# A change to a kernel

A Trainium2 kernel in Tile. Each change is traced through the code before it is run; then its result is given, and at the end why.

## The reference

~~~python
import numpy as np
import jax
import jax.numpy as jnp
def _softmax(x, axis=-1):
    return jax.nn.softmax(x, axis=axis)
def _gelu(x):
    return jax.nn.gelu(x, approximate=True)
def _silu(x):
    return jax.nn.silu(x)
def _sigmoid(x):
    return jax.nn.sigmoid(x)
def _layernorm(x, axis=-1, eps=1e-05):
    m = jnp.mean(x, axis=axis, keepdims=True)
    v = jnp.var(x, axis=axis, keepdims=True)
    return (x - m) / jnp.sqrt(v + eps)
def _scatter_add(tgt, idx, src, axis=0):
    return tgt.at[idx].add(src)
def _segment_sum(src, seg, n):
    return jax.ops.segment_sum(src, seg, n)
kernel_name = 'mk_xattn_ffn_d1_seqx_r4_c1189e'
def setup_inputs(seed: int=0):
    np.random.seed(seed)
    _w = jnp.asarray
    def _rec_inputs():
        import jax
        import jax.numpy as jnp
        _rk = jax.random.key(seed)
        x = -0.0003929 + 0.9999 * jax.random.normal(jax.random.fold_in(_rk, 1), (16, 112, 256), jnp.float32)
        _lenS = 112 - jax.random.randint(jax.random.fold_in(_rk, 7), (16,), 0, max(1, 112 // 4) + 1, jnp.int32)
        _lenS2 = 375 - jax.random.randint(jax.random.fold_in(_rk, 8), (16,), 0, max(1, 375 // 4) + 1, jnp.int32)
        _ctx_1024P = jax.random.normal(jax.random.fold_in(_rk, 11), (16, 16, 256), jnp.float32)
        _ctx_1024c = jax.random.dirichlet(jax.random.fold_in(_rk, 511), 0.3 * jnp.ones((16,), jnp.float32), (16, 375))
        _ctx_1024t = jnp.einsum('bsk,bkd->bsd', _ctx_1024c, _ctx_1024P)
        _ctx_1024t = _ctx_1024t * jax.lax.rsqrt(jnp.mean(jnp.square(_ctx_1024t)) + 1e-12) * 0.953939
        ctx_1024 = 2.81802e-05 + 1.00001 * (_ctx_1024t + 0.3 * jax.random.normal(jax.random.fold_in(_rk, 611), (16, 375, 256), jnp.float32))
        return (x, ctx_1024)
    x, ctx_1024 = _rec_inputs()
    def _L0_xattn_setup():
        import jax, jax.numpy as jnp
        import numpy as np
        DIM = 256
        B, TQ, TK = (8, 512, 512)
        key = jax.random.key(seed)
        ks = jax.random.split(key, 8)
        s = 1.0 / np.sqrt(DIM)
        return {'texto': jax.random.normal(ks[0], (B, TQ, DIM), dtype=jnp.float32), 'imagen': jax.random.normal(ks[1], (B, TK, DIM), dtype=jnp.float32), 'Wq': jax.random.normal(ks[2], (DIM, DIM), dtype=jnp.float32) * s, 'bq': jnp.zeros((DIM,), dtype=jnp.float32), 'Wk': jax.random.normal(ks[3], (DIM, DIM), dtype=jnp.float32) * s, 'bk': jnp.zeros((DIM,), dtype=jnp.float32), 'Wv': jax.random.normal(ks[4], (DIM, DIM), dtype=jnp.float32) * s, 'bv': jnp.zeros((DIM,), dtype=jnp.float32)}
    _L0_xattn_all = _L0_xattn_setup()
    _L0_xattn_in = {k: v for k, v in _L0_xattn_all.items() if k in ('Wq', 'bq', 'Wk', 'bk', 'Wv', 'bv')}
    del _L0_xattn_all
    def _L0_ffn_setup():
        import jax, jax.numpy as jnp
        import numpy as np
        B, S, H = (2, 256, 256)
        E, F = (8, 1024)
        GATE_TEMP = 0.1
        key = jax.random.key(seed)
        ks = jax.random.split(key, 6)
        s_h = 1.0 / np.sqrt(H)
        s_f = 1.0 / np.sqrt(F)
        return {'hidden_states': jax.random.normal(ks[0], (B, S, H), dtype=jnp.float32), 'w_router': jax.random.normal(ks[1], (H, E), dtype=jnp.float32) * s_h, 'w_gating': jax.random.normal(ks[2], (H, E), dtype=jnp.float32) * s_h, 'w_gate': jax.random.normal(ks[3], (E, H, F), dtype=jnp.float32) * s_h, 'w_up': jax.random.normal(ks[4], (E, H, F), dtype=jnp.float32) * s_h, 'w_down': jax.random.normal(ks[5], (E, F, H), dtype=jnp.float32) * s_f}
    _L0_ffn_all = _L0_ffn_setup()
    _L0_ffn_in = {k: v for k, v in _L0_ffn_all.items() if k in ('w_router', 'w_gating', 'w_gate', 'w_up', 'w_down')}
    del _L0_ffn_all
    return {'x': x, 'ctx_1024': ctx_1024, 'L0_xattn_Wq': _L0_xattn_in['Wq'], 'L0_xattn_bq': _L0_xattn_in['bq'], 'L0_xattn_Wk': _L0_xattn_in['Wk'], 'L0_xattn_bk': _L0_xattn_in['bk'], 'L0_xattn_Wv': _L0_xattn_in['Wv'], 'L0_xattn_bv': _L0_xattn_in['bv'], 'L0_ffn_w_router': _L0_ffn_in['w_router'], 'L0_ffn_w_gating': _L0_ffn_in['w_gating'], 'L0_ffn_w_gate': _L0_ffn_in['w_gate'], 'L0_ffn_w_up': _L0_ffn_in['w_up'], 'L0_ffn_w_down': _L0_ffn_in['w_down']}
def reference(x, ctx_1024, L0_xattn_Wq, L0_xattn_bq, L0_xattn_Wk, L0_xattn_bk, L0_xattn_Wv, L0_xattn_bv, L0_ffn_w_router, L0_ffn_w_gating, L0_ffn_w_gate, L0_ffn_w_up, L0_ffn_w_down):
    import jax
    import jax.numpy as jnp
    def _L0_xattn_ref(texto, imagen, Wq, bq, Wk, bk, Wv, bv):
        import jax, jax.numpy as jnp
        import numpy as np
        DIM = 256
        B, TQ, TK = (8, 512, 512)
        q = texto @ Wq + bq
        k = imagen @ Wk + bk
        v = imagen @ Wv + bv
        scale = 1.0 / jnp.sqrt(jnp.asarray(texto.shape[-1], dtype=q.dtype))
        scores = jnp.einsum('bqd,bkd->bqk', q, k) * scale
        attn = jax.nn.softmax(scores, axis=-1)
        return jnp.einsum('bqk,bkd->bqd', attn, v)
    def _L0_ffn_ref(hidden_states, w_router, w_gating, w_gate, w_up, w_down):
        import jax, jax.numpy as jnp
        import numpy as np
        B, S, H = (2, 256, 256)
        E, F = (8, 1024)
        GATE_TEMP = 0.1
        x = hidden_states
        router_probs = jax.nn.softmax(jnp.einsum('bsh,he->bse', x, w_router), axis=-1)
        gate_weights = jax.nn.softmax(jnp.einsum('bsh,he->bse', x, w_gating) / GATE_TEMP, axis=-1)
        g = jnp.einsum('bsh,ehf->ebsf', x, w_gate)
        u = jnp.einsum('bsh,ehf->ebsf', x, w_up)
        h = jax.nn.silu(g) * u
        expert_out = jnp.einsum('ebsf,efh->ebsh', h, w_down)
        cw = router_probs * gate_weights
        cw = cw / (jnp.sum(cw, axis=-1, keepdims=True) + 1e-09)
        out = jnp.einsum('ebsh,bse->bsh', expert_out, cw)
        return out
    x = x + _L0_xattn_ref(_layernorm(x, axis=-1), ctx_1024, L0_xattn_Wq, L0_xattn_bq, L0_xattn_Wk, L0_xattn_bk, L0_xattn_Wv, L0_xattn_bv)
    x = x + _L0_ffn_ref(_layernorm(x, axis=-1), L0_ffn_w_router, L0_ffn_w_gating, L0_ffn_w_gate, L0_ffn_w_up, L0_ffn_w_down)
    return x
_drawn_inputs = setup_inputs
def setup_inputs(seed=0):
    import zlib
    import numpy as np
    out = dict(_drawn_inputs(seed))
    spreads = {'L0_xattn_bq': (0.0, 0.312), 'L0_xattn_bk': (0.0, 0.8), 'L0_xattn_bv': (0.0, 0.1)}
    factors = {}
    for name, (base, spread) in spreads.items():
        noise = np.random.default_rng([zlib.crc32(name.encode()), seed]).standard_normal(out[name].shape)
        drawn = base * np.exp(spread * noise) if base else spread * noise
        out[name] = jnp.asarray(drawn.astype(out[name].dtype))
    for name, factor in factors.items():
        out[name] = (out[name] * factor).astype(out[name].dtype)
    return out
~~~

## The kernel

This version passes the check below.

~~~python
from contextlib import ExitStack
import concourse.bass as bass
import concourse.tile as tile
from concourse import mybir
from concourse.masks import make_identity
from concourse._compat import with_exitstack
F32 = mybir.dt.float32
FR = mybir.dt.float32r
AF = mybir.ActivationFunctionType
ALU = mybir.AluOpType
ET = mybir.EngineType
AX = mybir.AxisListType
PSUM = bass.MemoryType.PSUM
X_A11, X_A12, X_A22, X_S1, X_S2, X_S3, X_S4 = range(7)
W_B11, W_B22, W_B21, W_T1, W_T2, W_T3, W_T4 = range(7)
PROD = {
    1: (X_A11, W_B11),
    2: (X_A12, W_B21),
    3: (X_S4, W_B22),
    4: (X_A22, W_T4),
    5: (X_S1, W_T1),
    6: (X_S2, W_T2),
    7: (X_S3, W_T3),
}
@with_exitstack
def kernel_body(
    ctx: ExitStack,
    tc: tile.TileContext,
    x: bass.AP,
    cx: bass.AP,
    Wq: bass.AP,
    bq: bass.AP,
    Wk: bass.AP,
    bk: bass.AP,
    Wv: bass.AP,
    bv: bass.AP,
    w_router: bass.AP,
    w_gating: bass.AP,
    w_gate: bass.AP,
    w_up: bass.AP,
    w_down: bass.AP,
    out: bass.AP,
):
    nc = tc.nc
    P = 128
    B, TQ, D = x.shape
    TK = cx.shape[1]
    E, _, FF = w_gate.shape
    KC = D // P
    NJ = FF // (2 * P)
    NT = B * TQ
    KT = 125
    NK = TK // KT
    G = 4
    GT = G * TQ
    NH = 2
    HT = NT // NH
    HB = B // NH
    N = HT // 2
    NTT = HT // P
    SCALE = 1.0 / 16.0
    EPS = 1e-5
    out_f = out.rearrange("b t d -> (b t) d")
    cpool = ctx.enter_context(tc.tile_pool(name="const", bufs=1))
    fpool = ctx.enter_context(tc.tile_pool(name="ffn", bufs=2))
    apool = ctx.enter_context(tc.tile_pool(name="attn", bufs=2))
    spool = ctx.enter_context(tc.tile_pool(name="small", bufs=3))
    pspool = ctx.enter_context(tc.tile_pool(name="ps", bufs=1, space=PSUM))
    def f(t):
        return t.bitcast(F32)
    def psum(tag, name):
        return pspool.tile([P, 512], F32, tag=tag, name=name)
    TAGS_ALL = ["a", "A", "B", "C", "D0", "D1", "D2", "D3"]
    tags = {"list": TAGS_ALL, "n": 0}
    def psa(shape, name):
        t = psum(tags["list"][tags["n"] % len(tags["list"])], name)
        tags["n"] += 1
        n = 1
        for s in shape[1:]:
            n *= s
        v = t[: shape[0], :n]
        if len(shape) == 3:
            v = v.rearrange("p (a b) -> p a b", a=shape[1])
        return v
    ident = cpool.tile([P, P], F32, name="ident")
    make_identity(nc, ident)
    nhalf = cpool.tile([P, G], F32, name="nhalf")
    nc.vector.memset(nhalf, -0.5)
    warm = cpool.tile([P, G], F32, name="warm")
    nc.scalar.activation(warm, nhalf, AF.Exp)
    xs_hi = [cpool.tile([P, N], FR, name=f"xs_hi{i}") for i in range(7)]
    xs_lo = [cpool.tile([P, N], FR, name=f"xs_lo{i}") for i in range(7)]
    x1T = cpool.tile([P, KC, HT], F32, name="x1T")
    acc = [cpool.tile([P, D], F32, name=f"acc{t}") for t in range(NT // P)]
    cw = cpool.tile([P, NT // P, E], F32, name="cw")
    wv_sb = cpool.tile([P, KC, D], F32, name="wv_sb")
    m_sb = cpool.tile([P, KC, D], F32, name="m_sb")
    r_sb = cpool.tile([P, KC], F32, name="r_sb")
    bv_b = cpool.tile([P, D], F32, name="bv_b")
    v_b = cpool.tile([P, D], F32, name="v_b")
    bqk_b = cpool.tile([P, 1], F32, name="bqk_b")
    wr = cpool.tile([P, KC, 2 * E], F32, name="wr")
    xg = {}
    ctxs = {}
    def load_x(g):
        t = apool.tile([TQ, G, D], F32, tag="xg", name=f"xg{g}", bufs=3)
        nc.sync.dma_start(t, x[g * G : (g + 1) * G].rearrange("b t d -> t b d"))
        xg[g] = t
    def load_ctx(b, pool=apool, tag="ctx", bufs=2):
        t = pool.tile([KT, NK, D], F32, tag=tag, name=f"ctx{b}", bufs=bufs)
        nc.sync.dma_start(t, cx[b].rearrange("(c p) d -> p c d", p=KT))
        ctxs[b] = t
    wn = fpool.tile([P, 2, KC, D], F32, tag="hhi", name="wn", bufs=4)
    wT = fpool.tile([P, 2, KC, D], F32, tag="hlo", name="wT", bufs=4)
    bk_c = spool.tile([P, KC], F32, tag="bk_c", name="bk_c", bufs=1)
    b_b = fpool.tile([P, 2, D], F32, tag="dhi", name="b_b", bufs=2)
    bkb = cpool.tile([P, KC, P], F32, name="bkb")
    def load_weights():
        nc.scalar.dma_start(wn[:, 0], Wq.rearrange("(c p) d -> p c d", p=P))
        nc.sync.dma_start(wn[:, 1], Wk.rearrange("(c p) d -> p c d", p=P))
        with nc.allow_non_contiguous_dma(reason="bias columns"):
            nc.scalar.dma_start(bk_c, bk.rearrange("(c p) -> p c", p=P))
        for i, b in enumerate((bq, bk)):
            nc.scalar.dma_start(
                b_b[:, i], b.rearrange("(o d) -> o d", o=1).to_broadcast([P, D])
            )
        nc.scalar.dma_start(bv_b, bv.rearrange("(o d) -> o d", o=1).to_broadcast([P, D]))
        nc.scalar.dma_start(wv_sb, Wv.rearrange("(c p) d -> p c d", p=P))
        nc.scalar.dma_start(wr[:, :, :E], w_router.rearrange("(c p) e -> p c e", p=P))
        nc.scalar.dma_start(wr[:, :, E:], w_gating.rearrange("(c p) e -> p c e", p=P))
    def turn_weights():
        for s in range(2):
            for j in range(KC):
                ps = psa([P, D], f"ps_w{s}{j}")
                for i in range(KC):
                    nc.tensor.transpose(
                        ps[:, i * P : (i + 1) * P], wn[:, s, i, j * P : (j + 1) * P], ident
                    )
                nc.scalar.copy(wT[:, s, j, :], ps)
    def join_weights():
        for i in range(KC):
            ps = psa([P, D], f"ps_m{i}")
            for j in range(KC):
                nc.tensor.matmul(
                    ps, wT[:, 0, j, i * P : (i + 1) * P], wT[:, 1, j, :],
                    start=(j == 0), stop=(j == KC - 1),
                )
            nc.scalar.copy(m_sb[:, i, :], ps)
    def join_biases():
        junk = apool.tile([P, D], F32, tag="junk", name="junkb", bufs=1)
        for i in range(KC):
            nc.vector.tensor_tensor_reduce(
                out=junk, in0=wn[:, 1, i, :], in1=b_b[:, 0], scale=1.0, scalar=0.0,
                op0=ALU.mult, op1=ALU.add, accum_out=r_sb[:, i : i + 1],
            )
        nc.vector.tensor_tensor_reduce(
            out=junk, in0=b_b[:, 1], in1=b_b[:, 0], scale=1.0, scalar=0.0,
            op0=ALU.mult, op1=ALU.add, accum_out=bqk_b,
        )
        ps = psa([P, D], "ps_vb")
        for j in range(KC):
            nc.tensor.matmul(
                ps, bkb[:, j, :], wT[:, 0, j, :], start=(j == 0), stop=(j == KC - 1)
            )
        nc.vector.tensor_copy(v_b, ps)
    qkT = {}
    cs = {}
    def attn_group(g):
        xt = xg[g]
        st = spool.tile([TQ, G, nc.vector.BN_STATS_DIM], F32, tag="st4", name=f"sta{g}", bufs=2)
        mv = spool.tile([TQ, G, nc.vector.BN_AGGR_DIM], F32, tag="mv4", name=f"mva{g}", bufs=2)
        rs = spool.tile([TQ, G], F32, tag="rs4", name=f"rsa{g}", bufs=2)
        for i in range(G):
            if i % 2 == 0:
                yield "rest", 1
            nc.vector.bn_stats(st[:, i, :], xt[:, i, :])
            nc.vector.bn_aggr(mv[:, i, :], st[:, i, :])
        nc.vector.tensor_scalar_add(rs, mv[:, :, 1], EPS)
        nc.gpsimd.tensor_tensor(rs, rs, nhalf[:TQ, :G], op=ALU.pow)
        xn = apool.tile([TQ, G, D], F32, tag="xn", name=f"xn{g}", bufs=1)
        for i in range(G):
            if i % 2 == 0:
                yield "rest", 1
            nc.vector.tensor_scalar(
                xn[:, i, :], xt[:, i, :], mv[:, i, 0:1], rs[:, i : i + 1],
                op0=ALU.subtract, op1=ALU.mult,
            )
            nc.gpsimd.tensor_add(xt[:, i, :], xt[:, i, :], bv_b[:TQ])
        xnT = apool.tile([P, KC, GT], F32, tag="xnT", name=f"xnT{g}", bufs=1)
        c = spool.tile([TQ, G], F32, tag="c", name=f"c{g}", bufs=2)
        junk = apool.tile([TQ, D], F32, tag="junk", name=f"junk{g}", bufs=1)
        for k in range(KC):
            yield "end", None
            ps = psa([P, GT], f"ps_xT{g}_{k}")
            for i in range(G):
                nc.tensor.transpose(
                    ps[:, i * TQ : (i + 1) * TQ], xn[:, i, k * P : (k + 1) * P], ident[:TQ, :TQ]
                )
            nc.scalar.copy(xnT[:, k, :], ps)
        qk = apool.tile([P, KC, GT], F32, tag="qkT", name=f"qkT{g}")
        for m in range(KC):
            yield "end", None
            ps = psa([P, GT], f"ps_qk{g}_{m}")
            for k in range(KC):
                nc.tensor.matmul(
                    ps, m_sb[:, k, m * P : (m + 1) * P], xnT[:, k, :],
                    start=(k == 0), stop=(k == KC - 1),
                )
            nc.scalar.activation(qk[:, m, :], ps, AF.Identity, bias=r_sb[:, m : m + 1])
            for i in range(2 * m, 2 * m + 2):
                nc.vector.tensor_tensor_reduce(
                    out=junk, in0=xn[:, i, :], in1=v_b[:TQ], scale=1.0, scalar=0.0,
                    op0=ALU.mult, op1=ALU.add, accum_out=c[:, i : i + 1],
                )
        nc.vector.tensor_scalar(c, c, bqk_b[:TQ], None, op0=ALU.add)
        cs[g] = c
        qkT[g] = qk
    def attn_batch(b, spread):
        g, i = divmod(b, G)
        ct = ctxs[b]
        if spread:
            t = apool.tile([P, KC, TK], F32, tag="ctT", name=f"ctT{b}", bufs=1)
            ctT = [t[:, k, :] for k in range(KC)]
        else:
            ctT = [tmp("s", f"ctT{b}_{k}", 11)[:, :TK] for k in range(KC)]
        for k in range(KC):
            yield (("end", 1), ("mid", 0))[k]
            ps = psa([P, TK], f"ps_cT{b}_{k}")
            for c in range(NK):
                nc.tensor.transpose(
                    ps[:, c * KT : (c + 1) * KT], ct[:, c, k * P : (k + 1) * P], ident[:KT, :KT]
                )
            if k == 0 or spread:
                nc.scalar.copy(ctT[k], ps)
            else:
                nc.vector.tensor_copy(ctT[k], ps)
        yield "end", 0
        while g not in qkT:
            yield "end", 0
        sc = psa([TQ, TK], f"ps_s{b}")
        for k in range(KC):
            nc.tensor.matmul(
                sc, qkT[g][:, k, i * TQ : (i + 1) * TQ], ctT[k],
                start=(k == 0), stop=(k == KC - 1),
            )
        if spread:
            yield "head", 1
        mx = spool.tile([TQ, 1], F32, tag="mx", name=f"mx{b}")
        nc.vector.reduce_max(mx, sc, axis=AX.X)
        cb = cs[g][:, i : i + 1]
        nc.vector.tensor_scalar(mx, mx, cb, None, op0=ALU.add)
        nb = spool.tile([TQ, 1], F32, tag="nb", name=f"nb{b}")
        nc.vector.tensor_scalar(nb, cb, mx, SCALE, op0=ALU.subtract, op1=ALU.mult)
        yield "act", 1
        p = apool.tile([TQ, TK], F32, tag="p", name=f"p{b}")
        l = spool.tile([TQ, 1], F32, tag="l", name=f"l{b}")
        nc.scalar.activation(p, sc, AF.Exp, bias=nb, scale=SCALE, accum_out=l)
        if spread:
            nc.scalar.activation(warm, nhalf, AF.Silu)
        yield "end", 1
        pT = apool.tile([KT, NK, TQ], F32, tag="pT", name=f"pT{b}")
        ps = psa([KT, NK, TQ], f"ps_pT{b}")
        for c in range(NK):
            nc.tensor.transpose(ps[:, c, :], p[:, c * KT : (c + 1) * KT], ident[:TQ, :TQ])
        if spread:
            yield "act", 0
        nc.scalar.copy(pT, ps)
        rl = spool.tile([TQ, 1], F32, tag="rl", name=f"rl{b}")
        nc.vector.reciprocal(rl, l)
        yield "mid", 0
        aT = apool.tile([P, KC, TQ], F32, tag="aT", name=f"aT{b}", bufs=2)
        ps = psa([P, KC, TQ], f"ps_aT{b}")
        for k in range(KC):
            for c in range(NK):
                nc.tensor.matmul(
                    ps[:, k, :], ct[:, c, k * P : (k + 1) * P], pT[:, c, :],
                    start=(c == 0), stop=(c == NK - 1),
                )
        nc.scalar.copy(aT, ps)
        yield "end", 1
        po = psa([TQ, D], f"ps_o{b}")
        for k in range(KC):
            nc.tensor.matmul(po, aT[:, k, :], wv_sb[:, k, :], start=(k == 0), stop=(k == KC - 1))
        if spread:
            yield "rest", 0
        x1 = apool.tile([TQ, D], F32, tag="x1", name=f"x1_{b}", bufs=2)
        nc.vector.scalar_tensor_tensor(
            x1, po, rl, xg[g][:, i, :], op0=ALU.mult, op1=ALU.add
        )
        t0 = b * TQ
        while t0 < (b + 1) * TQ:
            tt, p0 = divmod(t0, P)
            n = min(P - p0, (b + 1) * TQ - t0)
            nc.sync.dma_start(acc[tt][p0 : p0 + n, :], x1[t0 - b * TQ : t0 - b * TQ + n, :])
            t0 += n
        st = spool.tile([TQ, nc.vector.BN_STATS_DIM], F32, tag="st1", name=f"stb{b}")
        mv = spool.tile([TQ, nc.vector.BN_AGGR_DIM], F32, tag="mv1", name=f"mvb{b}")
        nc.vector.bn_stats(st, x1)
        nc.vector.bn_aggr(mv, st)
        rs = spool.tile([TQ, 1], F32, tag="rs1", name=f"rsb{b}")
        nc.vector.tensor_scalar_add(rs, mv[:, 1:2], EPS)
        nc.gpsimd.tensor_tensor(rs, rs, nhalf[:TQ, :1], op=ALU.pow)
        yield "tail", 0
        x1n = apool.tile([TQ, D], F32, tag="x1n", name=f"x1n{b}", bufs=2)
        nc.vector.tensor_scalar(x1n, x1, mv[:, 0:1], rs, op0=ALU.subtract, op1=ALU.mult)
        yield "mid", 1
        ps = psa([P, KC, TQ], f"ps_x1T{b}")
        for k in range(KC):
            nc.tensor.transpose(ps[:, k, :], x1n[:, k * P : (k + 1) * P], ident[:TQ, :TQ])
        cols = slice((b % HB) * TQ, (b % HB + 1) * TQ)
        nc.scalar.copy(x1T[:, :, cols], ps)
    def blocks_of_x(c0, c1):
        return [x1T[:, k, s * N + c0 : s * N + c1] for s in range(2) for k in range(KC)]
    def split_x(i, src, c0, c1, eng):
        nc.scalar.copy(xs_hi[i][:, c0:c1], src)
        eng.tensor_sub(xs_lo[i][:, c0:c1], src, f(xs_hi[i][:, c0:c1]))
    def logits(h, ps, j):
        for k in range(KC):
            nc.tensor.matmul(
                ps[:, j, :], x1T[:, k, j * P : (j + 1) * P], wr[:, k, :],
                start=(k == 0), stop=(k == KC - 1),
            )
    def route(h):
        yield "mid", 1
        ps = psa([P, NTT, 2 * E], f"ps_lg{h}")
        for j in range(NTT):
            logits(h, ps, j)
        yield "tail", 1
        lg = spool.tile([P, NTT, 2, E], F32, tag="lg", name=f"lg{h}", bufs=1)
        nc.vector.tensor_copy(lg, ps.rearrange("p j (s e) -> p j s e", s=2))
        mx = spool.tile([P, NTT, 2], F32, tag="lmx", name=f"lmx{h}", bufs=1)
        nc.vector.reduce_max(mx, lg, axis=AX.X)
        nc.vector.tensor_sub(lg, lg, mx.unsqueeze(3).to_broadcast([P, NTT, 2, E]))
        yield "act", 0
        nc.scalar.activation(lg[:, :, 0, :], lg[:, :, 0, :], AF.Exp)
        nc.scalar.activation(lg[:, :, 1, :], lg[:, :, 1, :], AF.Exp, scale=10.0)
        yield "rest", 1
        sm = spool.tile([P, NTT, 2], F32, tag="lsm", name=f"lsm{h}", bufs=1)
        nc.vector.reduce_sum(sm, lg, axis=AX.X)
        nc.vector.reciprocal(sm, sm)
        nc.vector.tensor_mul(lg, lg, sm.unsqueeze(3).to_broadcast([P, NTT, 2, E]))
        yield "rest", 1
        pr = spool.tile([P, NTT, E], F32, tag="lpr", name=f"lpr{h}", bufs=1)
        nc.vector.tensor_mul(pr, lg[:, :, 0, :], lg[:, :, 1, :])
        ps_ = spool.tile([P, NTT], F32, tag="lps", name=f"lps{h}", bufs=1)
        nc.vector.reduce_sum(ps_, pr, axis=AX.X)
        nc.vector.tensor_scalar_add(ps_, ps_, 1e-9)
        nc.vector.reciprocal(ps_, ps_)
        nc.vector.tensor_mul(
            cw[:, h * NTT : (h + 1) * NTT, :], pr, ps_.unsqueeze(2).to_broadcast([P, NTT, E])
        )
    steps = [(h, e, j, m) for h in range(NH) for e in range(E) for j in range(NJ) for m in range(2)]
    wts = {}
    wds = {}
    raws = {}
    def load_raw(n):
        if n >= len(steps) or n in raws:
            return
        h, e, j, m = steps[n]
        src = (w_gate, w_up)[m]
        fs = slice(2 * j * P, (2 * j + 2) * P)
        raw = fpool.tile([P, 4, P], F32, tag="raw", name=f"raw{n}", bufs=4)
        nc.sync.dma_start(
            raw.rearrange("p (k s) f -> p k (s f)", k=KC),
            src[e, :, fs].rearrange("(k p) f -> p k f", p=P),
        )
        rd = None
        if m == 1:
            rd = fpool.tile([P, 2, D], F32, tag="rawd", name=f"rawd{n}", bufs=2)
            nc.sync.dma_start(rd, w_down[e, fs, :].rearrange("(s p) d -> p s d", p=P))
        raws[n] = (raw, rd)
    def load_t(n):
        if n >= len(steps):
            return
        load_raw(n)
        raw = raws[n][0]
        b12, b11, b22, b21 = (raw[:, i, :] for i in range(4))
        tt = fpool.tile([P, 4, P], F32, tag="tt", name=f"tt{n}", bufs=2)
        t1, t2, t3, t4 = (tt[:, i, :] for i in range(4))
        nc.gpsimd.tensor_sub(t1, b12, b11)
        nc.gpsimd.tensor_sub(t3, b22, b12)
        nc.gpsimd.tensor_sub(t2, b22, t1)
        nc.gpsimd.tensor_sub(t4, b21, t2)
        hi = fpool.tile([P, 7, P], FR, tag="whi", name=f"whi{n}", bufs=3)
        lo = fpool.tile([P, 7, P], FR, tag="wlo", name=f"wlo{n}", bufs=3)
        wts[n] = (hi, lo)
        tts[n] = tt
    def wparts(n):
        return ((slice(0, 3), raws[n][0][:, 1:4]), (slice(3, 7), tts[n]))
    def load_hi(n, part):
        if n < len(steps):
            d, w = wparts(n)[part]
            nc.scalar.copy(wts[n][0][:, d], w)
    def load_lo(n):
        if n < len(steps) and n not in ready:
            ready.add(n)
            for d, w in wparts(n):
                nc.gpsimd.tensor_sub(wts[n][1][:, d], w, f(wts[n][0][:, d]))
    ready = set()
    tts = {}
    def load_d(n):
        rd = raws[n][1]
        dhi = fpool.tile([P, 2, D], FR, tag="dhi", name=f"dhi{n}", bufs=2)
        dlo = fpool.tile([P, 2, D], FR, tag="dlo", name=f"dlo{n}", bufs=2)
        nc.scalar.copy(dhi, rd)
        nc.gpsimd.tensor_sub(dlo, rd, f(dhi))
        wds[n] = (dhi, dlo)
    PASSES = ((0, 0), (0, 1), (1, 0))
    downs = []
    banks = {}
    done = {}
    def down_group():
        n, h, e, fi, t, hs, first, last = downs.pop(0)
        if (h, e) not in banks:
            banks[(h, e)] = {}
        bk_ = banks[(h, e)]
        opening = t // 2 not in bk_
        if opening:
            gather(t // 2)
            bk_[t // 2] = psum(f"D{t // 2}", f"pd{h}_{e}_{t // 2}")
        pd = bk_[t // 2][:, (t % 2) * D : (t % 2 + 1) * D]
        for s, (a, w) in enumerate(PASSES):
            nc.tensor.matmul(
                pd, hs[a][:, t * P : (t + 1) * P], wds[n][w][:, fi, :],
                start=(opening and s == 0), stop=(last and s == 2), skip_group_check=True,
            )
        if last:
            done.setdefault(t // 2, []).append((h, e, t, pd))
    def gather(bank, aside=False):
        if len(done.get(bank, ())) < min(2, NTT - 2 * bank):
            return
        for h, e, t, pd in done.pop(bank):
            tt = h * NTT + t
            w = cw[:, tt, e : e + 1]
            if aside:
                y = fpool.tile([P, D], F32, tag="y", name=f"y{h}_{e}_{t}", bufs=2)
                nc.scalar.activation(y, pd, AF.Copy, scale=w)
                nc.gpsimd.tensor_add(acc[tt], acc[tt], y)
            else:
                nc.vector.scalar_tensor_tensor(
                    acc[tt], pd, w, acc[tt], op0=ALU.mult, op1=ALU.add
                )
            if e == E - 1:
                nc.sync.dma_start(out_f[tt * P : (tt + 1) * P, :], acc[tt])
    def prod(n, ps, i, start, stop):
        xi, wi = PROD[i]
        for s, (w, a) in enumerate(PASSES):
            nc.tensor.matmul(
                ps, wts[n][w][:, wi, :], (xs_hi, xs_lo)[a][xi],
                start=(start and s == 0), stop=(stop and s == 2), skip_group_check=True,
            )
    KEEP = 6
    def unwritten(d):
        n, _, _, fi, t = d[:5]
        halves = ((0,), (0, 1), (1,))[(t > 2) + (t > 3)]
        return n == newest[0] and any(f"hlo{T}{1 - fi}" in carry for T in halves)
    newest = [None]
    owed = [0]
    def fill(k, old_only=False):
        owed[0] += k
        while owed[0] and len(downs) > KEEP and not unwritten(downs[0]) and not (
            old_only and downs[0][0] == newest[0]
        ):
            down_group()
            owed[0] -= 1
        if len(downs) <= KEEP:
            owed[0] = 0
    sg = {}
    def tmp(tag, n, bufs=1):
        return fpool.tile([P, N], F32, tag=tag, name=f"{tag}_{n}", bufs=bufs)
    def silu(n, blk, src):
        s = tmp("s", f"{n}s", 11) if blk == (0, 0) else src
        nc.scalar.activation(s, src, AF.Silu)
        sg[blk] = s
    carry = {}
    def finish(*names):
        for name in names:
            if name in carry:
                carry.pop(name)()
    def parts(hid, blk):
        T, F = blk
        return [t[:, T * N : (T + 1) * N] for t in hid[F]]
    def keep_hidden(hid, blk):
        hi, lo = parts(hid, blk)
        s = sg[blk]
        nc.scalar.copy(hi, s)
        carry["hlo%d%d" % blk] = lambda: nc.vector.tensor_sub(lo, s, f(hi))
    def put_off(hid, blk, src):
        s = sg[blk]
        hi, lo = parts(hid, blk)
        carry["hf%d%d" % blk] = lambda: nc.vector.tensor_mul(s, s, src)
        carry["hhi%d%d" % blk] = lambda: nc.scalar.copy(hi, s)
        carry["hlo%d%d" % blk] = lambda: nc.vector.tensor_sub(lo, s, f(hi))
    waiting = []
    def offer(place, kind):
        for it in waiting:
            if it[1][0] == place and it[1][1] in (kind, None):
                it[1] = next(it[0], None)
                if it[1] is None:
                    waiting.remove(it)
                return
    def background(gen):
        waiting.append([gen, next(gen)])
    def step(n, new_x=None):
        h, e, j, m = steps[n]
        up = m == 1
        load_raw(n + 3)
        load_t(n + 2)
        load_lo(n + 1)
        if up:
            hid = [
                (
                    fpool.tile([P, HT], FR, tag="hhi", name=f"hhi{n}_{F}", bufs=4),
                    fpool.tile([P, HT], FR, tag="hlo", name=f"hlo{n}_{F}", bufs=4),
                )
                for F in range(2)
            ]
        def renew(*blocks):
            if new_x:
                for k in blocks:
                    new_x(k)
        pa, pb, pc = (psum(t, f"p{t}{n}")[:, :N] for t in "ABC")
        finish("hf10", "hf01", "lo_S3")
        if up:
            finish("hlo11")
            gather(1)
        offer("head", m)
        prod(n, pa, 1, True, False)
        v1 = tmp("v1", n, 2)
        nc.scalar.copy(v1, pa)
        finish("silu01", "hhi10", "hhi01")
        offer("act", m)
        renew("A11")
        prod(n, pb, 6, True, False)
        w16 = tmp("s", f"{n}w", 11)
        nc.vector.tensor_add(w16, v1, pb)
        if up:
            finish("hlo10")
            newest[0] = n
            finish("lo_A11")
        else:
            finish("hlo00", "hlo01")
            gather(2, True)
        load_hi(n + 2, 0)
        renew("S2")
        prod(n, pc, 5, True, False)
        fill(1, not up)
        prod(n, pa, 2, False, True)
        if up:
            nc.vector.tensor_mul(sg[(0, 0)], sg[(0, 0)], pa)
            load_hi(n + 2, 1)
            load_d(n)
            renew("S1")
        else:
            silu(n, (0, 0), pa)
            gather(3, True)
            load_hi(n + 2, 1)
        prod(n, pb, 7, False, False)
        u3 = tmp("s", f"{n}u", 11)
        nc.vector.tensor_add(u3, v1, pb)
        c22 = u3
        nc.vector.tensor_add(c22, u3, pc)
        offer("rest", m)
        fill(2)
        offer("mid", m)
        fill(1)
        if up:
            keep_hidden(hid, (0, 0))
            renew("A12")
        else:
            gather(0)
            silu(n, (1, 1), c22)
        prod(n, pb, 4, False, True)
        c21 = tmp("s", f"{n}c", 11)
        nc.vector.tensor_add(c21, v1, pb)
        if up:
            nc.vector.tensor_mul(sg[(1, 1)], sg[(1, 1)], c22)
            keep_hidden(hid, (1, 1))
            finish("lo_S1")
            offer("tail", m)
            renew("S3", "A22")
        else:
            silu(n, (1, 0), c21)
            offer("tail", m)
        fill(2)
        prod(n, pc, 3, False, True)
        c12 = w16
        nc.vector.tensor_add(c12, w16, pc)
        fill(1)
        offer("end", m)
        renew("S4")
        if up:
            for blk, src in (((1, 0), c21), ((0, 1), c12)):
                put_off(hid, blk, src)
        else:
            carry["silu01"] = lambda: silu(n, (0, 1), c12)
        if up:
            T_OF = (range(0, 3), range(4, NTT), range(3, 4))
            order = [(0, t) for t in T_OF[0]]
            order += [(1, t) for t in T_OF[1]]
            order += [(0, t) for t in T_OF[1]] + [(0, 3)]
            order += [(1, t) for t in T_OF[0]] + [(1, 3)]
            seen = set()
            for F, t in order:
                last = j == NJ - 1 and t in seen
                seen.add(t)
                downs.append((n, h, e, 1 - F, t, hid[F], j == 0, last))
    ctx.enter_context(tc.manual_schedule(engines={ET.PE, ET.DVE, ET.Activation, ET.Pool}))
    V, GP = nc.vector, nc.gpsimd
    def go(gen, n=1):
        for _ in range(n):
            next(gen, None)
    def ctx_early(b):
        load_ctx(b, fpool, ("hhi", "hlo")[b % 2], 4)
    FIRST = HB + 2
    start = [max(0, 2 * b - 2) for b in range(FIRST)]
    load_x(0)
    load_weights()
    for b in range(5):
        ctx_early(b)
    load_x(1)
    load_x(2)
    groups = {0: attn_group(0)}
    batches = {}
    at = [0] * FIRST
    def batch(b, n=1):
        if at[b] == 0:
            batches[b] = attn_batch(b, False)
            next(batches[b])
        go(batches[b], n)
        at[b] += n
    def tick(t, order=(3, 4, 2, 5, 6, 0, 1, 8, 7)):
        for s in order:
            for b in range(FIRST):
                if t - start[b] == s == at[b] and not (b >= HB and s == 8):
                    batch(b)
        for b in range(5, FIRST):
            if t == start[b] - 4:
                ctx_early(b)
    go(groups[0], 3)
    nc.vector.tensor_copy(bkb, bk_c.unsqueeze(2).to_broadcast([P, KC, P]))
    turn_weights()
    go(groups[0], 2)
    batch(0, 2)
    go(groups[0], 2)
    join_weights()
    batch(1, 2)
    join_biases()
    batch(2, 2)
    go(groups[0], 2)
    batch(0)
    batch(1)
    batch(3, 2)
    a_sum = []
    for tag in ("whi", "wlo"):
        t = fpool.tile([P, 2, N], F32, tag=tag, name=f"sx{tag}", bufs=3)
        a_sum += [t[:, 0, :], t[:, 1, :]]
    def sums(b, eng):
        c0 = (b - HB // 2) * TQ
        c1 = c0 + TQ
        a11, a12, a21, a22 = blocks_of_x(c0, c1)
        s1, s2, s3, s4 = (t[:, c0:c1] for t in a_sum)
        nc.vector.tensor_add(s1, a21, a22)
        nc.vector.tensor_sub(s2, s1, a11)
        split_x(X_S2, s2, c0, c1, eng)
        nc.vector.tensor_sub(s3, a11, a21)
        split_x(X_S1, s1, c0, c1, eng)
        nc.vector.tensor_sub(s4, a12, s2)
        split_x(X_S3, s3, c0, c1, eng)
        split_x(X_A22, a22, c0, c1, eng)
        split_x(X_S4, s4, c0, c1, eng)
    groups[1], groups[2], last = attn_group(1), None, start[HB - 1] + 8
    for t in range(3, last - 1):
        tick(t, (6, 4, 2, 0, 8) if t == last - 2 else (3, 4, 2, 5, 6, 0, 1, 8, 7))
        go(groups[1], {3: 3, 4: 2, 5: 1, 6: 1, 7: 2}.get(t, 0))
        if t == 8:
            groups[2] = attn_group(2)
        if 8 <= t <= 15:
            go(groups[2], 2 if t == 8 else 1)
        if t in (6, 8):
            load_t(t // 2 - 3)
        if t in (9, 11):
            load_hi(t // 2 - 4, 0)
            load_hi(t // 2 - 4, 1)
        if t == 10:
            load_lo(0)
        if t == 11:
            load_x(3)
        if t in (12, 14):
            i = t // 2 - 6
            split_x((X_A11, X_A12)[i], blocks_of_x(0, N)[i], 0, N, GP)
        if t in (last - 5, last - 3):
            sums(HB - 4 + (t - last + 5) // 2, GP)
    tick(last - 1, (3, 5, 4, 6))
    sums(HB - 2, GP)
    tick(last - 1, (7,))
    tick(last, (8,))
    sums(HB - 1, V)
    tick(last)
    tags["list"] = ["a"]
    def second_half():
        for b, place in ((HB + 1, ("mid", 0)), (HB, ("rest", 1))):
            yield place
            yield from batches[b]
        for b in range(FIRST, B):
            if b + 1 < B:
                load_ctx(b + 1)
            yield from attn_batch(b, True)
        yield from route(1)
        yield from sums_later()
    def sums_later():
        a11, a12, a21, a22 = blocks_of_x(0, N)
        for i in range(2):
            t = apool.tile([P, KC, GT], F32, tag="qkT", name=f"sx{i}b")
            a_sum[2 * i], a_sum[2 * i + 1] = t[:, 0, :], t[:, 1, :]
        s1, s2, s3, s4 = a_sum
        for o, u, v, op in (
            (s1, a21, a22, ALU.add), (s2, s1, a11, ALU.subtract),
            (s3, a11, a21, ALU.subtract), (s4, a12, s2, ALU.subtract),
        ):
            if o is not s2 and o is not s4:
                yield "rest", 1
            nc.gpsimd.tensor_tensor(o, u, v, op=op)
    def new_x(name):
        a11, a12, a21, a22 = blocks_of_x(0, N)
        s1, s2, s3, s4 = a_sum
        i, src = {
            "A11": (X_A11, a11), "A12": (X_A12, a12), "A22": (X_A22, a22), "S1": (X_S1, s1),
            "S2": (X_S2, s2), "S3": (X_S3, s3), "S4": (X_S4, s4),
        }[name]
        nc.scalar.copy(xs_hi[i], src)
        if name in ("A11", "S1", "S3"):
            carry["lo_" + name] = lambda: V.tensor_sub(xs_lo[i], src, f(xs_hi[i]))
        else:
            GP.tensor_sub(xs_lo[i], src, f(xs_hi[i]))
    load_ctx(FIRST)
    per_half = len(steps) // NH
    for n in range(len(steps)):
        if n == 0:
            background(route(0))
            background(second_half())
            background(attn_group(3))
        assert not (waiting and n == per_half - 1)
        step(n, new_x if n == per_half - 1 else None)
    KEEP = 0
    finish("hf10", "hf01", "hlo11", "hhi10", "hhi01", "hlo00", "hlo10", "hlo01")
    while downs:
        down_group()
        for bank in range(4):
            gather(bank)
_INS = [
    "x", "ctx_1024", "L0_xattn_Wq", "L0_xattn_bq", "L0_xattn_Wk", "L0_xattn_bk", "L0_xattn_Wv",
    "L0_xattn_bv", "L0_ffn_w_router", "L0_ffn_w_gating", "L0_ffn_w_gate", "L0_ffn_w_up",
    "L0_ffn_w_down",
]
_OUTS = [((16, 112, 256), "float32")]
def kernel(**inputs):
    import numpy as _np
    import concourse.bacc as _bacc
    import concourse.tile as _tile
    from concourse import mybir as _mybir
    from concourse.bass_utils import run_bass_kernel_spmd as _run
    nc = _bacc.Bacc("TRN2", target_bir_lowering=False, num_devices=1)
    arrays, args = {}, []
    for name in _INS:
        a = _np.ascontiguousarray(inputs[name])
        arrays[f"in_{name}_dram"] = a
        args.append(
            nc.dram_tensor(
                f"in_{name}_dram", a.shape, _mybir.dt.from_np(a.dtype), kind="ExternalInput"
            ).ap()
        )
    for i, (shape, dtype) in enumerate(_OUTS):
        dt = _mybir.dt.from_np(_np.dtype(dtype))
        args.append(nc.dram_tensor(f"out_{i}_dram", shape, dt, kind="ExternalOutput").ap())
    with _tile.TileContext(nc) as tc:
        kernel_body(tc, *args)
    r = _run(nc, [arrays], core_ids=[0])
    got = tuple(r.results[0][f"out_{i}_dram"] for i in range(len(_OUTS)))
    return got[0]
~~~

## The check

Each version is built for the chip and then run in the instruction-level simulator with its race detector on. The run must end, and the outputs must be finite and agree with the reference within bounds. A version can fail by a data race, a semaphore race, a deadlock, NaN or inf, wrong values, a read of memory that it has not written, or a refusal by the build. The simulator fills memory that was never written with NaN and refuses most reads of bytes that still belong to an earlier tile. Tile gives a tile its slot at its first write; tiles of one tag take their slots in the order in which the code first writes them, while other ready work may be reordered; a deadlock over slots is found when the kernel is built.

## Change 1, to the kernel above

~~~diff
--- before.py
+++ after.py
@@ -492,10 +492,11 @@
         carry["hhi%d%d" % blk] = lambda: nc.scalar.copy(hi, s)
         carry["hlo%d%d" % blk] = lambda: nc.vector.tensor_sub(lo, s, f(hi))
     waiting = []
+    newstep=[0]
     def offer(place, kind):
         for it in waiting:
             if it[1][0] == place and it[1][1] in (kind, None):
-                it[1] = next(it[0], None)
+                print('OFF',newstep[0],place,kind,it[0].gi_frame.f_locals.get('b') , it[0].__name__);it[1] = next(it[0], None)
                 if it[1] is None:
                     waiting.remove(it)
                 return
@@ -504,6 +505,7 @@
     def step(n, new_x=None):
         h, e, j, m = steps[n]
         up = m == 1
+        newstep[0] = n
         load_raw(n + 3)
         load_t(n + 2)
         load_lo(n + 1)
@@ -560,6 +562,7 @@
         nc.vector.tensor_add(u3, v1, pb)
         c22 = u3
         nc.vector.tensor_add(c22, u3, pc)
+        crowded = any(it[1] == ("rest", 0) for it in waiting)
         offer("rest", m)
         fill(2)
         offer("mid", m)
@@ -568,7 +571,7 @@
             keep_hidden(hid, (0, 0))
             renew("A12")
         else:
-            gather(0)
+            gather(0, crowded)
             silu(n, (1, 1), c22)
         prod(n, pb, 4, False, True)
         c21 = tmp("s", f"{n}c", 11)
@@ -736,10 +739,14 @@
     load_ctx(FIRST)
     per_half = len(steps) // NH
     for n in range(len(steps)):
+        if n == 4:
+            waiting.insert(0, None)
+            background(route(0))
+            waiting[0] = waiting.pop()
         if n == 0:
-            background(route(0))
             background(second_half())
             background(attn_group(3))
+        if waiting and n == per_half - 1: print('LEFT', [(w[0].__name__, w[1]) for w in waiting])
         assert not (waiting and n == per_half - 1)
         step(n, new_x if n == per_half - 1 else None)
     KEEP = 0
~~~

### Trace

1. The diff, in order.
 - `newstep=[0]` and a `print` in `offer`: Python only.
 - `newstep[0] = n` in `step`: Python only.
 - `crowded` is computed before `offer("rest", m)`. It looks for ("rest", 0) entries.
 - `gather(0, crowded)`: PSUM bank D0 may now drain through ACT into tag `y`, then Pool into `acc`.
 - `background(route(0))` moves from n == 0 to n == 4, placed at `waiting[0]`. It touches `x1T`, `wr`, tag "a", `lg`, `cw`. A `print('LEFT', ...)` is added.

2. Does the print raise? `it[0].gi_frame` exists while a generator is suspended, and finished ones leave `waiting`. `.get('b')` gives None where no `b` exists. The placeholder `None` is replaced before any `offer` runs, because `background` only calls `next(gen)` and appends. The list handling ends with route first.

3. Is the `aside` branch legal for bank 0? `nc.scalar.activation(y, pd, AF.Copy, scale=w)` reads PSUM on ACT and writes SBUF. Pool then adds two SBUF tiles, so GpSimd never touches PSUM. `y` has two slots and bank 0 has two tiles, t = 0 and 1. Banks 2 and 3 use the same form, and `acc[tt]` is a tracked tile. Closed.

4. Is `cw` written before its first read? Route's places are ("mid",1), ("tail",1), ("act",0), ("rest",1), ("rest",1). Starting at n = 4 and standing first, they run at step 5 mid, 5 tail, 6 act, 7 rest and 9 rest. Expert 0 ends with step 7 (NJ = 4, two steps each), which appends 14 downs behind 6 older ones. Step 8's seven fills take the 6 old ones and index 0; step 9's take indices 1 to 7. The last products for t = 4 and 5 are indices 6 and 7, so bank 2 is first gathered in step 10. `cw` is written in step 9: closed, with one step to spare.

5. Is `x1T` still the first half when route(0) reads it? NT = 1792, HT = 896, HB = 8. `logits` reads `x1T[:, k, j * P : (j + 1) * P]` for j 0..6, which is all 896 columns. Batches 8 and up write the same tile: `cols = slice((b % HB) * TQ, ...)`. Batch 9 therefore writes columns 112:224.

6. When does batch 9 write? FIRST = 10, start[9] = 16, last = 20. Ticks 16 to 20 run its s = 0..4, so it stops at the ("mid", 0) yield after pT. `second_half` takes batch 9 first, with place ("mid", 0). With route absent it is first in `waiting`:
 - step 0, mid: aT, next ("end", 1);
 - step 1, end: po, next ("tail", 0);
 - step 2, tail: `x1` and its statistics came in step 1; now x1n, next ("mid", 1);
 - step 3, mid: transposes and `nc.scalar.copy(x1T[:, :, cols], ps)`.

 The old start let logits run in step 1 mid, ahead of this. Now logits run in step 5 mid, after it.

7. Does anything order route first? Within each engine that it lists the code order is held by `manual_schedule`, and Tile's dependency on `x1T` makes the step 5 matmul wait for the step 3 copy. That is a properly ordered read of newer data: no race, and finite values. Tokens 112 to 223 of half 0 (row 1 of the batch) get logits from row 9's tokens. `cw[:, 0:7, :]` carries those weights into `gather`.

8. Is the expert work affected too? `xs_hi` and `xs_lo` were split from `x1T` before the steps, so the products use row 1. Only the mixing weights are foreign. With `scale=10.0` on the gating logits they are peaked, so the chosen experts differ for most of those 112 tokens.

9. Does batch 8 overwrite columns 0:112 as well? Its ("rest", 1) runs in step 5, but route takes mid in step 5, so its write falls in step 7, after logits. Those columns survive.

10. Could a deadlock or the assertion come first? `ps_lg` holds tag "a" from step 5 mid to step 5 tail, and no other `psa` falls between. attn_group(3) takes its rests at steps 1, 3, 11 and 13, against 1, 9, 11 and 13 before. Both finish the rests at 13, so `second_half` is not delayed and the assertion at n = 63 meets an empty list as before.

11. Weighing: the certain fault is the overwritten `x1T` in step 6, seen as wrong expert weights for one row of sixteen. No race, slot cycle or NaN precedes it. The forecast is finite wrong values.

Verdict before the run: it gives wrong values (chance of passing: 4 in 100).

### Result

The version gave wrong values.

~~~text
output 0 (16, 112, 256): relative error 1.465e-01 (under 2e-2 is asked for); farthest at (1, 82, 71): -2.3370749950408936 for 1.2984936237335205
~~~

## Trying a fix

Steps 6 and 7 of the trace found this fault: with `if n == 4:` the logits read columns 112:224 after batch 9 replaced them. The message's farthest point (1, 82, 71) lies in row 1, the row those columns hold, and 1.465e-01 is over the 2e-2 bound. A repair must start route(0) before step 3.

~~~diff
--- before.py
+++ after.py
@@ -740,5 +740,5 @@
     per_half = len(steps) // NH
     for n in range(len(steps)):
-        if n == 4:
+        if n == 2:
             waiting.insert(0, None)
             background(route(0))
~~~

Standing first at n = 2, route takes the mid of step 3, before batch 9's copy, now in step 5. `cw` is written in step 7, before the first gather in step 10. Batch 8 moves to step 9, and `second_half` ends in step 57, still ahead of the assertion at 63. Group 3 keeps rests 1, 3, 11 and 13. Tag "a" stays unshared between logits and their copy. The shifted `crowded` steps are the small remaining risk. Chance of passing: 93 in 100.

The patched version passed the check.

The pass agrees with logits in step 3 ahead of batch 9's copy, now in step 5, and the patch cures the fault; the patched version was not run on a chip. It gives up two of the four steps of delay. "A repair must start route(0) before step 3" is too strong: holding batch 9's last part back until after the logits would also do, though no run tested that.

## Why change 1 failed

The rule comes from the code: `x1T` has one buffer with columns reused through `b % HB`, so program order must put the last read before the overwrite. Before the change, the start at `if n == 0:` protected these lines: logits ran in step 1, ahead of batch 9's copy in step 3. A chip would be harmed too: the code itself orders the read after the newer write, so the wrong rows are consumed whatever the timing.

The trace in hindsight. Step 6 decided it, with step 7 carrying the read of newer data into `cw`; both hold. In step 8, "the chosen experts differ for most of those 112 tokens" was a guess; the result names one wrong element of the output, and shows neither which experts were chosen nor for how many tokens. The result settles that no assertion, race or deadlock came first. The `aside` drain of step 3 stays in the patched version, which passed, so it raised nothing there either.

To carry over. When a change delays a background reader of a buffer whose columns are reused, step every generator through its offers and find the first overwrite of those columns before the new read. A tracked dependency orders the accesses as written, and does not restore the older data.
